# A change to a kernel

A Trainium2 kernel in raw Bass. Each change is traced through the code before it is run; then its result is given, and at the end why.

## The inputs

From the reference program:

~~~python
kernel_name = 'mk_gnn_ffn_d2_gnn_r8_8fb75c'
~~~

The reference program's inputs, by name, type and shape:

~~~text
x: float32 [1250, 512]
src: int32 [20000]
dst: int32 [20000]
edge_weight: float32 [20000]
L0_gnn_eps: float32 []
L0_gnn_W1: float32 [512, 1024]
L0_gnn_b1: float32 [1024]
L0_gnn_g1: float32 [1024]
L0_gnn_be1: float32 [1024]
L0_gnn_W2: float32 [1024, 512]
L0_gnn_b2: float32 [512]
L0_gnn_g2: float32 [512]
L0_gnn_be2: float32 [512]
L0_ffn_gate_w: float32 [1, 512, 8]
L0_ffn_experts: float32 [8, 512, 512]
L1_gnn_weight: float32 [512, 512]
L1_ffn_rw: float32 [7, 512]
L1_ffn_rb: float32 [7]
L1_ffn_w1: float32 [8, 512, 2048]
L1_ffn_b1: float32 [8, 2048]
L1_ffn_w2: float32 [8, 2048, 512]
L1_ffn_b2: float32 [8, 512]
~~~

## The kernel

This version passes the check below. Parts that the changes do not touch are left out, as marked.

~~~python
from contextlib import ExitStack
import numpy as np
import concourse.bass as bass
from concourse import mybir
F32 = mybir.dt.float32
F32R = mybir.dt.float32r
F16 = mybir.dt.float16
BF16 = mybir.dt.bfloat16
I32 = mybir.dt.int32
ACT = mybir.ActivationFunctionType
ALU = mybir.AluOpType
X = mybir.AxisListType.X
N = 1250
D = 512
TR = 125
NT = N // TR
EVEN_ROWS = 112
KD = D // 128
EDGES = 20000
EB = 125
NB = EDGES // EB
EQ = NB // 2
WIN = 32
NW = -(-N // WIN)
NC = NT * 128
ND = NW * WIN
SLOTS = 4
GROUP = NW // NT
KEY = 2048
HID0 = 1024
KH0 = HID0 // 128
NE = 8
TOP = N // NE
PLACES = 160
NP = NE * PLACES
# ... lines 36 to 42 stand in the diff
SINKHORN = 8
BLOCKS = [(0, 418), (418, 834), (834, 1250)]
BW = 418
TBLOCKS = [(0, 418), (418, 836), (836, 1250)]
TBW = 418
SHIFTS = [26, 22, 18, 14, 10, 6, 2, 0]
HIGH = 5
DG_TOP, DG_STEP, DG_FIRST, DG_END = 0, 8, 16, 18
C_ID, C_ONE, C_BLK, C_TRI, C_LSEL, C_LONE, C_ROW = 0, 128, 256, 384, 512, 536, 539
C_I32, C_W2K, C_BLKNO, C_PLACE, C_FIRST, C_MASK, C_FAR, C_I10 = 540, 572, 612, 772, 780, 788, 868, 869
C_Q = C_I10 + NC
C_G = C_Q + 128
C_TOKEN = C_G + NG
C_END = C_TOKEN + 2 * NT
def shape_constants():
    c = np.zeros((128, C_END), np.float32)
    p = np.arange(128)
    c[:, C_ID:C_ID + 128] = np.eye(128)
    c[:, C_ONE:C_ONE + 128] = 1
    c[:, C_BLK:C_BLK + 128] = p[:, None] // 16 == p[None] // 16
    c[:, C_TRI:C_TRI + 128] = p[:, None] <= p[None]
    for depth in range(3):
        for e in range(NE):
            node, bit = 2**depth - 1 + (e >> (3 - depth)), (e >> (2 - depth)) & 1
            c[node, C_LSEL + 8 * depth + e] = 1 if bit else -1
            c[e, C_LONE + depth] = 0 if bit else 1
    c[:, C_ROW] = p
    c[:, C_I32:C_I32 + WIN] = np.arange(WIN)
    c[:, C_W2K:C_W2K + NW] = KEY * np.arange(NW)
    c[:, C_BLKNO:C_BLKNO + NB] = (2 * np.arange(EQ)[None] + np.arange(2)[:, None]).reshape(-1)
    c[:, C_PLACE:C_PLACE + NE] = PLACES * np.arange(NE)
    c[:, C_FIRST:C_FIRST + NE] = p[:, None] == 16 * np.arange(NE)
    c[:, C_MASK:C_MASK + NE * NT] = np.arange(NE * NT) % NT != 0
    c[:, C_FAR] = FAR + p
    i10 = np.full((NT, 128), -1.0)
    i10[:, :TR] = np.arange(N).reshape(NT, TR)
    c[:, C_I10:C_Q] = i10.reshape(-1)
    c[:, C_Q:C_G] = np.arange(128)
    c[:, C_G:C_TOKEN] = np.arange(NG)
    token = TR * np.arange(NT)[None] + p[:, None]
    c[:, C_TOKEN:] = np.stack([token // 128 * 128 - NOBODY, token % 128], 2).reshape(128, 2 * NT)
    digits = np.zeros((128, DG_END), np.float32)
    tried = np.zeros((128, len(SHIFTS) + 1), np.float32)
    for r, s in enumerate(SHIFTS):
        limit = 4 if r == len(SHIFTS) - 1 else 16
        used = p % 16 < limit - 1
        tried[:, r] = np.where(used, (p % 16 + 1) * 2.0**s, 0)
        digits[:, DG_TOP + r] = np.where(used, TOP, 2 * N)
# ... lines 91 to 96 left out
REG = X_AT + NT * D * 4
A1_END = REG + NT * ND * 4
XN_AT = REG + 6 * NT * ND + 2 * NT * D * 4 + 2 * KD * N * 4 + 4096
A0_BYTES = NT * ND * 2
ROWS = NT * D * 4
COLS = KD * N * 4
# ... lines 103 to 115 left out
        self.engine, self.semaphore, self.n = None, semaphore, 0
    def on(self, engine):
        self.engine = engine
        return self
    def mark(self, ins):
        ins.then_inc(self.semaphore, 1)
        self.n += 1
        return self.n
    def wait(self, n=None):
        self.engine.wait_ge(self.semaphore, self.n if n is None else n)
    def then(self, ins):
        n = self.mark(ins)
        self.wait()
        return n
# ... lines 130 to 134 left out
def phase_edges(nc, sem, g):
    room = Room(nc, g.scratch_at)
# ... lines 137 to 184 left out
    with nc.Block() as block:
        @block.sync
        def _(sp):
            for to, of in loads:
                sp.dma_start(to, of).then_inc(loaded, 16)
            sp.dma_start(i10f[:, :], g.consts_d[:, C_I10:C_Q]).then_inc(i10_loaded, 16)
# ... lines 191 to 197 left out
        def _(v):
# ... lines 199 to 207 left out
            s.mark(v.scalar_tensor_tensor(out=keyrem[:, 0, :], in0=win_i[:, :], scalar=float(KEY),
                                          in1=raw_i[:, 0, :], op0=ALU.mult, op1=ALU.add))
# ... lines 210 to 213 left out
            for a in range(4):
                at.spread = s.mark(v.tensor_scalar(spread[:, a, :], g.ones[0:EQ, 0:NW], extent[:, a:a + 1], None,
                                                   ALU.mult))
# ... lines 217 to 228 left out
            s.then(v.tensor_scalar(meets1[:, :], ext[:, 0], g.rowno[0:NW, :], None, ALU.is_le))
            s.then(v.scalar_tensor_tensor(out=meets[:, :], in0=ext[:, 1], scalar=g.rowno[0:NW, :],
                                          in1=meets1[:, :], op0=ALU.is_ge, op1=ALU.mult))
            s.mark(v.scalar_tensor_tensor(out=pick[:, 0, :], in0=meets[:, :], scalar=-256.0,
                                          in1=g.blkno[0:NW, :], op0=ALU.mult, op1=ALU.add))
            s.then(v.tensor_tensor(pick[:, 1, :], meets[:, :], g.blkno[0:NW, :], ALU.mult))
            s.mark(v.tensor_reduce(ends[:, 0:1], pick[:, 0, :], X, ALU.min))
            s.then(v.tensor_reduce(ends[:, 1:2], pick[:, 1, :], X, ALU.max))
            s.mark(v.tensor_scalar(lohi[:, 0:1], ends[:, 0:1], 256.0, float(NB - 1), ALU.add, ALU.min))
# ... lines 238 to 242 left out
            s.then(v.tensor_tensor(d[:, :, 0, :], rem16[:, :, :],
                                   iota16[:, :].unsqueeze(1).to_broadcast(shape), ALU.is_equal))
            s.mark(v.tensor_tensor(d[:, :, 3, :], d[:, :, 0, :], parts[:, :, 2:3].to_broadcast(shape), ALU.mult))
            for c in range(2):
                v.wait_ge(part_spread, c + 1)
                s.mark(v.tensor_tensor(d[:, :, 1 + c, :], d[:, :, 0, :], part16[:, c, :, :], ALU.mult))
# ... lines 249 to 285 left out
def phase_adjacency(nc, sem, g):
    room = Room(nc, g.scratch_at)
    S = room("src_onehot", [EB, SLOTS, NC], BF16)
# ... lines 289 to 312 left out
    with nc.Block() as block:
        @block.vector
        def _(v):
# ... lines 316 to 320 left out
            for w in range(NW):
                i, j = divmod(w, GROUP)
                lo, hi = bounds[j]
                for p in range(PAIRS):
                    v.wait_ge(used, w * PAIRS + p + 1)
                    for u in (2 * p, 2 * p + 1):
                        ins = v.tensor_scalar(S[:, u, :], g.i10[:, :], float(KEY * w),
                                              g.key[:, bass.ds(lo + u, 1)], ALU.add, ALU.is_equal)
                    ins.then_inc(made, 1)
                with v.Fori(lo + SLOTS, hi) as b:
                    v.wait_ge(more_used, v.snap(n))
                    v.tensor_scalar(S_more[:, :], g.i10[:, :], float(KEY * w), g.key[:, bass.ds(b, 1)],
                                    ALU.add, ALU.is_equal).then_inc(more_made, 1)
# ... lines 334 to 418 left out
class NormSteps:
# ... lines 420 to 423 left out
    def step(self, i):
# ... lines 425 to 430 left out
        if 0 <= i - self.LAG < NT:
# ... lines 432 to 435 left out
            v.scalar_tensor_tensor(out=g.shift[:, t:t + 1], in0=g.meanvar[:, t, 0:1], scalar=-1.0,
                                   in1=g.rstd[:, t:t + 1], op0=ALU.mult, op1=ALU.mult).then_inc(self.sems.ready, 1)
# ... lines 438 to 456 left out
def bn_scale_shift(v, s, g, var, dev, n, mean, var_ap, bias, gamma, beta, scale, shift, scratch):
# ... lines 458 to 462 left out
    s.then(v.tensor_tensor(scale, scratch[3], gamma, ALU.mult))
    s.then(v.tensor_tensor(scratch[1], scratch[1], scale, ALU.mult))
def phase_gnn0(nc, sem, g):
# ... lines 466 to 469 left out
    R = g.rows_cut
# ... lines 471 to 473 left out
    W2_first = Room(nc, A1_END + A0_BYTES + 8 * 4096)("W2_cut_first", [128, 2, 2, D], F32R)
    W2_rest = Room(nc, A1_END + A0_BYTES + 2 * ROWS + COLS)("W2_cut_rest", [128, KH0 - 2, 2, D], F32R)
    room = Room(nc, A1_END + 2 * COLS)
# ... lines 477 to 479 left out
    cut = sem("g0_cut")
# ... lines 481 to 524 left out
    with nc.Block() as block:
# ... lines 526 to 539 left out
        def _(q):
# ... lines 541 to 547 left out
            q.tensor_tensor(g.gate_part[:, :, :], by_tile, g.rstd[:, :].unsqueeze(2).to_broadcast(shape),
                            ALU.mult).then_inc(gate_step, 1)
            q.tensor_tensor(g.gate_base[:, :, :], g.shift[:, :].unsqueeze(2).to_broadcast(shape),
                            gate_sum.unsqueeze(1).to_broadcast(shape), ALU.mult).then_inc(gate_step, 1)
# ... lines 552 to 670 left out
        def _(v):
# ... lines 672 to 718 left out
            v.scalar_tensor_tensor(out=g.shift[:, :], in0=g.meanvar[:, :, 0], scalar=-1.0, in1=g.rstd[:, :],
                                   op0=ALU.mult, op1=ALU.mult).then_inc(shifted, 1)
# ... lines 721 to 723 left out
            for t in range(NT):
                v.wait_ge(r_lo, t + 1)
                v.wait_ge(residual, t + 1)
                v.tensor_scalar(g.xn[:, t, :], g.xn[:, t, :], g.eps0[0:TR, :], None, ALU.mult).then_inc(scaled, 1)
# ... lines 728 to 763 left out
    def produce(t, i, out):
        c = slice(i * TR, (i + 1) * TR)
        for k in range(KD):
            ins = cut_products(t, out, (g.gthi[:, k, c], g.gtlo[:, k, c]),
                               (g.WThi[:, k, :], g.WTlo[:, k, :]), k == 0, k == KD - 1)
        return ins
    return produce
def turn_groups():
    return [(t, c, min(4, NT - c)) for t in range(NT) for c in range(t, NT, 4)]
TURNS = len(turn_groups())
TURNS_IN_SINKHORN = SINKHORN + 2
assert TURNS == TURNS_IN_SINKHORN + len(SHIFTS)
def turn_bank(i):
    return 2 * (i % 3) if i < TURNS_IN_SINKHORN else 5
def turn_tensor(t, g, turned, moved, i):
    r, c0, n = turn_groups()[i]
    if i >= TURNS_IN_SINKHORN:
        t.wait_ge(moved, 2 * i)
    elif i >= 3:
        t.wait_ge(moved, 2 * (i - 2))
    for j in range(n):
        t.transpose(g.psum[0:TR, turn_bank(i), j * TR:(j + 1) * TR],
                    g.A1T[0:TR, c0 + j, r * TR:(r + 1) * TR], g.ident[0:TR, 0:TR])
        ins = t.transpose(g.psum[0:TR, turn_bank(i) + 1, j * TR:(j + 1) * TR],
                          g.A1T[0:TR, r, (c0 + j) * TR:(c0 + j + 1) * TR], g.ident[0:TR, 0:TR])
    ins.then_inc(turned, 1)
def turn_scalar(a, g, turned, moved, i):
    r, c0, n = turn_groups()[i]
    a.wait_ge(turned, i + 1)
    a.activation(g.A1T[0:TR, r, c0 * TR:(c0 + n) * TR], g.psum[0:TR, turn_bank(i), 0:n * TR],
                 ACT.Copy).then_inc(moved, 1)
    a.wait_ge(moved, 2 * i + 1)
    a.activation(g.A1T[0:TR, c0:c0 + n, r * TR:(r + 1) * TR],
                 g.psum[0:TR, turn_bank(i) + 1, 0:n * TR].rearrange("p (c w) -> p c w", c=n),
                 ACT.Copy).then_inc(moved, 1)
def phase_route(nc, sem, g, produce, rows):
    room = Room(nc, g.route_at)
    gT = g.gT
    P16 = room("plan_sixteen_times", [TR, NT, NE, 16], F32)
    above_c = room("above_candidate", [128, N], F32)
    assert room.next <= g.route_end
    room = Room(nc, g.route_at2)
    gates = room("gates", [TR, NT, NE], F32)
    gate_shift = room("gate_shift", [TR, NT, NE], F32)
    tables = room("place_tables", [128, C_END - C_Q], F32)
    tables16 = room("place_tables_bf16", [128, C_TOKEN - C_Q], BF16)
    hot_place = room("place_onehot", [TR, NT, 128], BF16)
    hot_group = room("group_onehot", [TR, NT, NG], BF16)
    token_part = room("token_by_group", [TR, NT, NG, 2], BF16)
    token = room("token_of_place_f32", [128, NG], F32)
    place_i = room("place_i", [TR, NT], I32)
    digits_i = room("place_digits_i", [TR, 2, NT], I32)
    digits = room("place_digits", [TR, 2, NT], BF16)
    plan = room("plan", [TR, NT, NE], F32)
    rank, chosen = (room(name, [TR, NE, NT], F32) for name in ("rank", "chosen"))
    above, equal, active = (room(name, [TR, NE, NT], BF16) for name in ("above", "equal", "active"))
    ident16, ones16, upto16, blk16 = (room(name, [128, 128], BF16) for name in (
        "identity_bf16", "ones_bf16", "upto_bf16", "groups_bf16"))
    step16 = room("digit_steps_bf16", [128, DG_END - DG_STEP], BF16)
    small = Room(nc, g.route_small)
    colsum = small("colsum", [TR, NE], F32)
    rcol = small("rcol", [TR, NE], F32)
    rowsum = small("rowsum", [TR, NT], F32)
    rrow = small("rrow", [TR, NT], F32)
    bits = small("threshold_bits", [128, 1], I32)
    low_bits = small("threshold_low_bits", [128, 1], I32)
    cand = small("candidate_bits", [128, 1], I32)
    count = small("count", [128, 1], F32)
    enough = small("enough", [128, 1], BF16)
    diag = small("threshold_diag", [128, NE], F32)
    need = small("need", [TR, NE], F32)
    place = small("place", [TR, NT], F32)
    is_out = small("is_out", [TR, NT], F32)
    at = Record()
    at.tried = [None] * len(SHIFTS)
    produced = sem("c_produced")
    added = sem("c_added")
    stats = g.norm.next_rows()
    normed = sem("c_normed")
    gated = sem("r_gated")
    copied = sem("r_copied")
    to_sum = sem("r_to_sum")
    moved = sem("r_moved")
    to_count = sem("r_to_count")
    counted = sem("r_counted")
    back = sem("r_back")
    applied = sem("r_applied")
    turned_a = sem("r_turned_a")
    moved_a = sem("r_moved_a")
    tables_in = sem("r_tables_in")
    tables_cut = sem("r_tables_cut")
    w_hi = sem("r_w_hi")
    w_lo = sem("r_w_lo")
    V = g.psum[:, 0:5, 0:2 * TR]
    by_expert = plan[:, :, :].rearrange("p t e -> p e t")
    def flat(ap):
        return ap.rearrange("p e t -> p (e t)")
    def make_bf16(v, s):
        for to, of in ((ident16, g.ident), (ones16, g.ones), (blk16, g.blk16)):
            s.mark(v.tensor_copy(to[:, :], of))
        s.mark(v.tensor_tensor(upto16[:, :], g.upto, g.ones, ALU.subtract))
        at.steps_made = s.mark(v.tensor_copy(step16[:, :], g.digits[:, DG_STEP:DG_END]))
    with nc.Block() as block:
        @block.vector
        def _(v):
            s = g.steps.on(v)
            lo, hi = BLOCKS[0]
            for d in range(KD // 2, KD):
                at.scaled = s.mark(v.tensor_scalar(g.yT[:, d, lo:hi], g.yT[:, d, lo:hi], g.bn.scale[:, d:d + 1],
                                                   g.bn.shift[:, d:d + 1], ALU.mult, ALU.add))
# ... lines 874 to 898 left out
            s.mark(v.tensor_tensor(gates[:, :, :], gates[:, :, :], g.rstd[:, :].unsqueeze(2).to_broadcast(shape),
                                   ALU.mult))
            s.then(v.tensor_tensor(gate_shift[:, :, :], g.shift[:, :].unsqueeze(2).to_broadcast(shape),
                                   g.x_gates[:, NT * NE:(NT + 1) * NE].unsqueeze(1).to_broadcast(shape), ALU.mult))
            s.then(v.tensor_tensor(gates[:, :, :], gates[:, :, :], gate_shift[:, :, :], ALU.add))
            s.then(v.tensor_scalar(plan[:, :, :], gates[:, :, :], FLOOR, None, ALU.max))
            for i in range(SINKHORN):
# ... lines 906 to 909 left out
                s.then(v.tensor_tensor(plan[:, :, :], plan[:, :, :], rcol[:, :].unsqueeze(1).to_broadcast([TR, NT, NE]),
                                       ALU.mult))
                s.then(v.tensor_reduce(rowsum[:, :], plan[:, :, :], X, ALU.add))
                s.then(v.reciprocal(rrow[:, :], rowsum[:, :]))
                s.then(v.tensor_tensor(plan[:, :, :], plan[:, :, :], rrow[:, :].unsqueeze(2).to_broadcast([TR, NT, NE]),
                                       ALU.mult))
# ... lines 916 to 918 left out
            for r, shift in enumerate(SHIFTS):
# ... lines 920 to 930 left out
                v.tensor_scalar(enough[:, :], count[:, :], g.digits[:, DG_TOP + r:DG_TOP + r + 1], float(2**shift),
                                ALU.is_ge, ALU.mult).then_inc(to_count, 1)
# ... lines 933 to 936 left out
            at.threshold = s.mark(v.tensor_scalar(diag[:, :], g.first16[:, :], bits[:, :].bitcast(F32), None, ALU.mult))
            v.wait_ge(back, 1)
            least = g.psum[0:TR, 7, 0:NE].unsqueeze(2).to_broadcast([TR, NE, NT])
            s.mark(v.tensor_tensor(above[:, :, :], by_expert, least, ALU.is_gt))
            at.compared = s.mark(v.tensor_tensor(equal[:, :, :], by_expert, least, ALU.is_equal))
            v.wait_ge(back, 2)
            s.mark(v.tensor_reduce(need[:, :], g.psum[0:TR, 7, 0:NE * NT].rearrange("p (e t) -> p e t", e=NE),
                                   X, ALU.add))
            def running():
                s.then(v.tensor_tensor_scan(flat(rank[:, :, :]), g.not_first_tile[0:TR, :],
                                            g.psum[0:TR, 6, 0:NE * NT], 0.0, ALU.mult, ALU.add))
                s.then(v.tensor_tensor(flat(rank[:, :, :]), flat(rank[:, :, :]), g.psum[0:TR, 5, 0:NE * NT],
                                       ALU.add))
            running()
            s.then(v.tensor_scalar(need[:, :], need[:, :], -1.0, float(TOP), ALU.mult, ALU.add))
            s.then(v.tensor_tensor(rank[:, :, :], rank[:, :, :], need[:, :].unsqueeze(2).to_broadcast([TR, NE, NT]),
                                   ALU.is_le))
            s.then(v.tensor_tensor(rank[:, :, :], rank[:, :, :], equal[:, :, :], ALU.mult))
            s.then(v.tensor_tensor(chosen[:, :, :], above[:, :, :], rank[:, :, :], ALU.add))
            at.active = s.mark(v.scalar_tensor_tensor(out=active[:, :, :], in0=by_expert, scalar=0.5,
                                                      in1=chosen[:, :, :], op0=ALU.is_gt, op1=ALU.mult))
            s.then(v.tensor_reduce(is_out[:, :], chosen[:, :, :].rearrange("p e t -> p t e"), X, ALU.add))
            s.then(v.tensor_scalar(is_out[:, :], is_out[:, :], 1.0, None, ALU.add))
            s.then(v.reciprocal(is_out[:, :], is_out[:, :]))
            v.wait_ge(back, 3)
            running()
            s.then(v.tensor_tensor(rank[:, :, :], rank[:, :, :],
                                   g.place0[0:TR, :].unsqueeze(2).to_broadcast([TR, NE, NT]), ALU.add))
            s.then(v.tensor_tensor(rank[:, :, :], rank[:, :, :], active[:, :, :], ALU.mult))
            s.then(v.tensor_reduce(place[:, :], rank[:, :, :].rearrange("p e t -> p t e"), X, ALU.max))
            s.then(v.tensor_scalar(place_i[:, :], place[:, :], -1.0, None, ALU.add))
            s.mark(v.tensor_single_scalar(digits_i[:, 0, :], place_i[:, :], 127, ALU.bitwise_and))
            s.then(v.tensor_single_scalar(digits_i[:, 1, :], place_i[:, :], 7, ALU.logical_shift_right))
            s.then(v.tensor_copy(digits[:, :, :], digits_i[:, :, :]))
            v.wait_ge(tables_cut, 1)
            s.then(v.tensor_tensor(hot_group[:, :, :], digits[:, 1, :].unsqueeze(2).to_broadcast([TR, NT, NG]),
                                   tables16[0:TR, C_G - C_Q:C_TOKEN - C_Q].unsqueeze(1).to_broadcast([TR, NT, NG]),
                                   ALU.is_equal))
            numbers = tables[0:TR, C_TOKEN - C_Q:].rearrange("p (t a) -> p t a", a=2)
            s.mark(v.tensor_tensor(token_part[:, :, :, :], hot_group[:, :, :].unsqueeze(3).to_broadcast([TR, NT, NG, 2]),
                                   numbers.unsqueeze(2).to_broadcast([TR, NT, NG, 2]), ALU.mult))
            at.hot = s.mark(v.tensor_tensor(hot_place[:, :, :], digits[:, 0, :].unsqueeze(2).to_broadcast([TR, NT, 128]),
                                            tables16[0:TR, 0:128].unsqueeze(1).to_broadcast([TR, NT, 128]),
                                            ALU.is_equal))
            s.mark(v.scalar_tensor_tensor(out=g.share[:, :], in0=place[:, :], scalar=1.0, in1=is_out[:, :],
                                          op0=ALU.min, op1=ALU.mult))
            v.wait_ge(back, 4)
            s.then(v.tensor_reduce(token[:, :], g.psum[:, 0, 0:2 * NG].rearrange("p (g a) -> p g a", a=2),
                                   X, ALU.add))
            s.mark(v.tensor_scalar(g.token_of[:, :], token[:, :], float(NOBODY), float(N - 1), ALU.add, ALU.min))
            s.mark(v.tensor_scalar(g.owner_of[:, :], token[:, :], float(NOBODY), None, ALU.add))
        @block.tensor
        def _(t):
            def gate_part(j):
                b, d = divmod(j, KD)
                lo, hi = BLOCKS[b]
                ins = t.matmul(g.psum[0:NE, 4 + b, 0:hi - lo], g.gate[:, d, :], g.yT[:, d, lo:hi],
                               start=d == 0, stop=d == KD - 1)
                if d == KD - 1:
                    ins.then_inc(gated, 1)
            def gate_turn(b):
                t.wait_ge(copied, b + 1)
                for i in ((0, 1, 2), (3, 4, 5), (6, 7, 8, 9))[b]:
                    ins = t.transpose(g.psum[0:TR, 7, i * NE:(i + 1) * NE], gT[:, i * TR:(i + 1) * TR],
                                      g.ident[0:NE, 0:NE])
                return ins
            for i in range(NT):
                if i == 0:
                    t.wait_ge(g.steps.semaphore, at.applied)
                    t.wait_ge(applied, 2)
                elif i in (3, 6):
                    t.wait_ge(applied, 2 + KD * (i // 3))
                if i >= 4:
                    t.wait_ge(added, i - 3)
                produce(t, i, g.psum[0:TR, i % 4, :]).then_inc(produced, 1)
                if 3 <= i < 9:
                    gate_part(2 * i - 6)
                    gate_part(2 * i - 5)
            gate_turn(0)
            gate_turn(1)
            gate_turn(2).then_inc(moved, 1)
            t.wait_ge(added, NT)
            turn_tensor(t, g, turned_a, moved_a, 0)
            for i in range(SINKHORN):
                t.wait_ge(to_sum, i + 1)
                t.matmul(g.psum[0:TR, 6, 0:NE], g.ones[0:TR, 0:TR], colsum[:, :], start=True,
                         stop=True).then_inc(moved, 1)
                turn_tensor(t, g, turned_a, moved_a, 1 + i)
            turn_tensor(t, g, turned_a, moved_a, 1 + SINKHORN)
            t.wait_ge(g.steps.semaphore, at.steps_made)
            for c in range(2):
                t.matmul(g.psum[:, 7, 16 + c:17 + c], ident16[:, :],
                         step16[:, DG_FIRST - DG_STEP + c:DG_FIRST - DG_STEP + c + 1], start=c == 0, stop=False,
                         skip_group_check=True)
            t.wait_ge(g.steps.semaphore, at.planned)
            t.wait_ge(moved_a, 2 * TURNS_IN_SINKHORN)
            for i in range(NT):
                ins = t.transpose(g.psum[:, i // 2, i % 2 * TR:(i % 2 + 1) * TR],
                                  P16[:, i, :, :].rearrange("p e c -> p (e c)"), g.ident[0:TR, 0:TR])
            ins.then_inc(moved, 1)
# ... lines 1037 to 1057 left out
            t.wait_ge(g.steps.semaphore, at.hot)
            for i in range(NT):
                ins = t.matmul(g.psum[:, 0, 0:2 * NG], hot_place[:, i, :],
                               token_part[:, i, :, :].rearrange("p g a -> p (g a)"), start=i == 0, stop=i == NT - 1)
            ins.then_inc(back, 1)
        @block.scalar
        def _(a):
            def apply(b, d):
                lo, hi = BLOCKS[b]
                a.activation(g.yT[:, d, lo:hi], g.yT[:, d, lo:hi], ACT.Relu, bias=g.bn.shift[:, d:d + 1],
                             scale=g.bn.scale[:, d:d + 1]).then_inc(applied, 1)
            def cut_w(e, k):
                a.wait_ge(g.w_loaded[e], 16)
                a.activation((g.ewhi0, g.ewhi1)[e][:, k, :], g.eraw[:, e, k, :], ACT.Copy).then_inc(w_hi, 1)
            for d in range(KD // 2):
                apply(0, d)
            for d in range(KD):
                apply(1, d)
            for i in range(NT + 2):
                j = i - 2
                if i < NT:
                    deviation(a, g, stats, i)
                if i in (1, 2):
                    apply(2, 2 * i - 2)
                    apply(2, 2 * i - 1)
                if 0 <= j < NT:
                    a.wait_ge(stats.ready, stats.after(j))
                    norm_rows(a, g, rows, j).then_inc(normed, 1)
                if i in (3, 5, 7):
                    b = (i - 3) // 2
                    lo, hi = BLOCKS[b]
                    a.wait_ge(gated, b + 1)
                    a.activation(gT[:, lo:hi], g.psum[0:NE, 4 + b, 0:hi - lo], ACT.Copy).then_inc(copied, 1)
            for i in range(TURNS):
                turn_scalar(a, g, turned_a, moved_a, i)
                if i < 2 * KD:
                    cut_w(i // KD, i % KD)
        @block.gpsimd
        def _(q):
            q.wait_ge(tables_in, 16)
            q.tensor_copy(tables16[:, :], tables[:, 0:C_TOKEN - C_Q]).then_inc(tables_cut, 1)
        @block.sync
        def _(sp):
            for e in range(2):
                sp.dma_start(g.eraw[:, e], g.experts[e].rearrange("(k p) d -> p k d", p=128)).then_inc(
                    g.w_loaded[e], 16)
            sp.dma_start(tables[:, :], g.consts_d[:, C_Q:C_END]).then_inc(tables_in, 16)
# ... lines 1105 to 1110 stand in the diff
                    g.w_loaded[e], 16)
class Gather1:
    RING = 3
    def __init__(self, sem, g):
        self.g = g
        self.hi_cut = sem("g1_hi")
        self.lo_cut = sem("g1_lo")
        self.used = sem("g1_used")
        self.summed = sem("g1_summed")
        self.t_hi = sem("g1_thi")
        self.t_lo = sem("g1_tlo")
        self.order = [(b, k) for b in range(3) for k in range(NT)]
    def scalar_chunk(self, a, i):
        g, (b, k) = self.g, self.order[i]
        lo, hi = BLOCKS[b]
        if i >= self.RING:
            a.wait_ge(self.used, i - self.RING + 1)
        a.activation(g.a1hi[:, i % self.RING, 0:hi - lo], g.A1T[0:TR, k, lo:hi], ACT.Copy).then_inc(self.hi_cut, 1)
    def scalar_drain(self, a, b):
        g, (lo, hi) = self.g, BLOCKS[b]
        a.wait_ge(self.summed, b + 1)
        for d in range(KD):
            a.activation(g.gthi[:, d, lo:hi], g.psum[:, b % 2 * 4 + d, 0:hi - lo], ACT.Copy).then_inc(self.t_hi, 1)
    def scalar_rest(self, a):
        for i in range(NT, 3 * NT):
            if i % NT == 2:
                self.scalar_drain(a, i // NT - 1)
            self.scalar_chunk(a, i)
        self.scalar_drain(a, 2)
    def vector_chunk(self, v, i):
        g, (b, k) = self.g, self.order[i]
        lo, hi = BLOCKS[b]
        v.wait_ge(self.hi_cut, i + 1)
        v.tensor_tensor(g.a1lo[:, i % self.RING, 0:hi - lo], g.A1T[0:TR, k, lo:hi],
                        g.a1hi[:, i % self.RING, 0:hi - lo].bitcast(F32), ALU.subtract).then_inc(self.lo_cut, 1)
    def vector_drain(self, v, b):
        g, (lo, hi) = self.g, BLOCKS[b]
        for d in range(KD):
            v.wait_ge(self.t_hi, b * KD + d + 1)
            v.tensor_tensor(g.gtlo[:, d, lo:hi], g.psum[:, b % 2 * 4 + d, 0:hi - lo],
                            g.gthi[:, d, lo:hi].bitcast(F32), ALU.subtract).then_inc(self.t_lo, 1)
    def vector_rest(self, v):
        for i in range(NT, 3 * NT):
            if i % NT == 3:
                self.vector_drain(v, i // NT - 1)
            self.vector_chunk(v, i)
        self.vector_drain(v, 2)
    def tensor(self, t, rows_cut):
        g = self.g
        for i, (b, k) in enumerate(self.order):
            lo, hi = BLOCKS[b]
            if b == 0:
                t.wait_ge(rows_cut, k + 1)
            if k == 0 and b == 2:
                t.wait_ge(self.t_lo, KD)
            t.wait_ge(self.lo_cut, i + 1)
            for d in range(KD):
                f = slice(d * 128, (d + 1) * 128)
                ins = cut_products(t, g.psum[:, b % 2 * 4 + d, 0:hi - lo], (g.r1hi[:, k, f], g.r1lo[:, k, f]),
                                   (g.a1hi[:, i % self.RING, 0:hi - lo], g.a1lo[:, i % self.RING, 0:hi - lo]),
                                   k == 0, k == NT - 1)
            ins.then_inc(self.used, 1)
            if k == NT - 1:
                t.matmul(g.psum[:, b % 2 * 4 + 3, 0:2], g.zeros[:, :], g.zeros[:, 0:2], start=False,
                         stop=True, skip_group_check=True).then_inc(self.summed, 1)
def phase_experts(nc, sem, g):
    turned = sem("x_turned")
    x_hi = sem("x_hi")
    x_lo = sem("x_lo")
    w_hi = sem("x_whi")
    w_lo = sem("x_wlo")
    summed = sem("x_summed")
    copied = sem("x_copied")
    stored = [sem("x_stored0"), sem("x_stored1"), sem("x_stored2"), sem("x_stored3")]
    fetched = [sem(f"x_fetched{i}") for i in range(NT // 2)]
    back = [sem(f"x_back{i}") for i in range(NG // 2 + 1)]
    owners_out = sem("x_owners_out")
    owners_in = sem("x_owners_in")
    added = sem("x_added")
    stats = g.norm.next_rows()
    normed = sem("x_normed")
    r_hi = sem("x_rhi")
    r_lo = sem("x_rlo")
    w2_in = sem("x_w")
    wt = sem("x_wt")
    wt_hi = sem("x_wt_hi")
    wt_lo = sem("x_wt_lo")
    gather = Gather1(sem, g)
    def arrival(i):
        return i if i < 2 else 1 + i // 2
    def cut_buffers(e):
        return (g.ewhi0, g.ewlo0) if e % 2 == 0 else (g.ewhi1, g.ewlo1)
# ... lines 1203 to 1209 stand in the diff
                                     bounds_check=N - 1, oob_is_err=False).then_inc(back[arrival(i)], 16)
            for i in range(NG // 2 + 1):
                q.wait_ge(back[i], 16 if i < 2 else 32)
            q.wait_ge(owners_in, 16)
            for c in range(2 * NE):
# ... lines 1215 to 1221 stand in the diff
                         allow_slow_non_contiguous=True).then_inc(owners_out, 16)
            sp.wait_ge(owners_out, 16)
            sp.dma_start(g.owner_by_chunk[:, :], g.owner_d.rearrange("(c p) a -> p (c a)", p=CH),
                         allow_slow_non_contiguous=True).then_inc(owners_in, 16)
            for c in range(2 * NE):
                if c % 2 == 0 and 4 <= c // 2 + 3 < NE:
                    e = c // 2 + 3
                    sp.wait_ge(w_lo, e - 3)
                    sp.dma_start(g.eraw[:, e % 2], g.experts[e].rearrange("(k p) d -> p k d", p=128)).then_inc(
                        g.w_loaded[e % 2], 16)
                if c == NG:
                    sp.wait_ge(x_lo, NG)
# ... lines 1234 to 1240 stand in the diff
                                 token_rows[lo:hi, t:t + 2, :]).then_inc(fetched[t // 2], 16)
        @block.scalar
        def _(a):
            def cut_w(e):
                a.wait_ge(g.w_loaded[e % 2], 16 * (e // 2 + 1))
                a.wait_ge(summed, 2 * (e - 1))
                a.activation(cut_buffers(e)[0][:, :, :], g.eraw[:, e % 2], ACT.Copy).then_inc(w_hi, 1)
            def cut_x(i):
                a.wait_ge(turned, i + 1)
                a.activation(g.gxhi[:, :, i * 128:(i + 1) * 128],
                             g.psum[:, i % 4, :].rearrange("p (k c) -> p k c", k=KD), ACT.Copy).then_inc(x_hi, 1)
            cut_x(0)
            cut_x(1)
            for e in range(NE):
                if 1 <= e < NE - 1:
                    cut_w(e + 1)
                for h in range(2):
                    c = 2 * e + h
                    a.wait_ge(summed, c + 1)
                    if c >= 4:
                        a.wait_ge(stored[c % 4], 16 * (c // 4))
                    a.activation(g.y_rows[:, c % 4, :], g.psum[0:CH, 4 + c % 4, :], ACT.Copy).then_inc(copied, 1)
                    if c + 2 < NG:
                        cut_x(c + 2)
            for k in range(KD):
                a.wait_ge(wt, k + 1)
                a.activation(g.WThi[:, k, :], g.psum[:, k, :], ACT.Copy).then_inc(wt_hi, 1)
            for t in range(NT + 2):
                if t >= 2:
                    a.wait_ge(stats.ready, stats.after(t - 2))
                    norm_rows(a, g, g.xn1, t - 2).then_inc(normed, 1)
                    a.wait_ge(normed, t - 1)
                    a.activation(g.r1hi[:, t - 2, :], g.xn1[:, t - 2, :], ACT.Copy).then_inc(r_hi, 1)
                    gather.scalar_chunk(a, t - 2)
                if t < NT:
                    deviation(a, g, stats, t)
            gather.scalar_rest(a)
        @block.vector
        def _(v):
            def cut_w(e):
                hi, lo = cut_buffers(e)
                v.wait_ge(w_hi, e - 1)
                v.tensor_tensor(lo[:, :, :], g.eraw[:, e % 2], hi[:, :, :].bitcast(F32),
                                ALU.subtract).then_inc(w_lo, 1)
            s = g.steps.on(v)
            def cut_x(i):
# ... lines 1287 to 1292 left out
            for e in range(NE):
                if 1 <= e < NE - 1:
                    cut_w(e + 1)
                for i in (2 * e + 2, 2 * e + 3):
                    if i < NG:
# ... lines 1298 to 1303 left out
            for t in range(NT + 3):
                if t < NT:
                    v.wait_ge(fetched[t // 2], 32)
                    v.scalar_tensor_tensor(out=g.x_rows[:, t, :], in0=g.fetched_rows[:, t, :],
                                           scalar=g.share[:, t:t + 1], in1=g.x_rows[:, t, :],
                                           op0=ALU.mult, op1=ALU.add).then_inc(added, 1)
# ... lines 1310 to 1318 left out
        def _(t):
# ... lines 1320 to 1329 left out
            for e in range(NE):
# ... lines 1331 to 1333 left out
                for h in range(2):
# ... lines 1335 to 1344 left out
                    if c + 2 < NG:
# ... lines 1346 to 1360 left out
def tree_buffers(nc, g, low, middle, high):
    room = Room(nc, low)
    xf_at = room.next
    g.xf = room("f_xT", [128, KD, NPAD], F32)
    over = Room(nc, xf_at)
    g.w2hi = over("w2_hi", [128, 2, 2, D], F32R)
    g.w2lo = over("w2_lo", [128, 2, 2, D], F32R)
    g.b2b = over("b2_by_token", [128, 2, D], F32)
    room.next = max(room.next, over.next)
# ... lines 1370 to 1381 left out
    room = Room(nc, middle)
# ... lines 1383 to 1385 left out
    g.hhi = room("hidden_hi", [128, 4, N], F32R)
    hidden_at = room.next
    g.hlo = room("hidden_lo", [128, 4, N], F32R)
    g.hid = Room(nc, hidden_at)("hidden", [128, 4, N], F32)
    g.middle_end = room.next
    room = Room(nc, high)
    g.raw1 = room("w1_raw", [128, KD, 256], F32)
    raw2_at = room.next
    g.raw2 = room("w2_raw", [128, 2, D], F32)
# ... lines 1395 to 1400 left out
    g.node_z = room("node_z", [7, N], F32)
# ... lines 1402 to 1405 left out
def phase_tree(nc, sem, g, produce, rows):
# ... lines 1407 to 1450 left out
    PRODUCTS = counts("D B1 C1 A1 A2 E B2 A3 B3 A4 F B4 A5 B5 C2 A6")
# ... lines 1452 to 1515 left out
    with nc.Block() as block:
# ... lines 1517 to 1552 left out
        def _(q):
# ... lines 1554 to 1589 left out
            q.tensor_tensor(g.pairs[:, :, :].rearrange("p t (n b) -> p t n b", n=2),
                            g.branch[:, :, :, 0:1].to_broadcast([TR, NT, 2, 2]), by_node[:, :, 1:3, :],
                            ALU.mult).then_inc(leaf_step, 1)
            q.wait_ge(leaf_step, 1)
            q.tensor_tensor(g.leaf[:, :, :].rearrange("p t (n b) -> p t n b", n=4),
                            g.pairs[:, :, :].unsqueeze(3).to_broadcast([TR, NT, 4, 2]), by_node[:, :, 3:7, :],
                            ALU.mult).then_inc(leaf_made, 1)
# ... lines 1597 to 1599 left out
        def _(a):
# ... lines 1601 to 1699 left out
            for G in range(1, GROUPS):
                copy(G, "P6", "D", 0, 1, BX)
# ... lines 1702 to 1890 left out
        def _(v):
# ... lines 1892 to 1959 left out
            def add_b2(Q):
# ... lines 1961 to 1966 left out
                for i in B2_TILES[Q % 4]:
# ... lines 1968 to 1971 left out
                    v.scalar_tensor_tensor(out=g.x_rows[:, i, :], in0=g.b2b[0:TR, e % 2, :],
                                           scalar=g.leaf[:, i, e:e + 1], in1=g.x_rows[:, i, :],
                                           op0=ALU.mult, op1=ALU.add).then_inc(b2_added, 1)
            def add_y(Q, i):
# ... lines 1976 to 1981 left out
                v.scalar_tensor_tensor(out=g.x_rows[:, i, :], in0=g.psum[0:TR, i % Y_BANKS, :],
                                       scalar=g.leaf[:, i, e:e + 1], in1=g.x_rows[:, i, :],
                                       op0=ALU.mult, op1=ALU.add).then_inc(y_added, 1)
# ... lines 1985 to 1991 left out
            def less_both(to, a, b):
                v.scalar_tensor_tensor(out=to, in0=a, scalar=-1.0, in1=b, op0=ALU.mult,
# ... lines 1994 to 2002 left out
            v.memset(g.xf[:, :, N:NPAD], 0.0).then_inc(x_pad, 1)
# ... lines 2004 to 2141 left out
def gnn_ffn_kernel(nc, x, src, dst, edge_weight, gnn0_eps, gnn0_W1, gnn0_b1, gnn0_g1, gnn0_be1, gnn0_W2,
                   gnn0_b2, gnn0_g2, gnn0_be2, gate_w, experts, gnn1_weight, rw, rb, w1, b1, w2, b2,
                   consts_d, bits_d, out):
    with ExitStack() as ctx:
# ... lines 2146 to 2165 left out
        g.rowno = g.small[:, C_ROW:C_ROW + 1]
# ... lines 2167 to 2189 left out
        g.token_of = keep("token_of_place", [128, NG], I32)
        g.owner_of = keep("owner_of_place", [128, NG], I32)
# ... lines 2192 to 2203 left out
        bn.b = keep("bn_mean", [128, KH0], F32)
        bn.c = keep("bn_dev", [128, KH0], F32)
        bn.d = keep("bn_rdev", [128, KH0], F32)
        bn.scale = keep("bn_scale", [128, KH0], F32)
        bn.shift = keep("bn_shift", [128, KH0], F32)
        g.route_small = keep.next
        assert keep.next + 32 * 20 <= X_AT, keep.next
        g.x_rows = Room(nc, X_AT)("x_rows", [TR, NT, D], F32)
        room = Room(nc, REG)
        g.A1T = room("A1T", [128, NT, ND], F32)
        g.A0T = room("A0T", [128, NT, ND], BF16)
        g.D_all = room("dst_onehot", [EB, NB + SLOTS, 4, WIN], BF16)
        g.D_flat = g.D_all[:, :, :, :].rearrange("p b a w -> p (b a w)")
        g.i10 = room("i10", [EB, NC], F16)
        g.scratch_at = room.next
        g.xn = Room(nc, XN_AT)("xn", [TR, NT, D], F32)
        phase_edges(nc, sem, g)
        phase_adjacency(nc, sem, g)
        room = Room(nc, A1_END + A0_BYTES)
        g.rows_cut = room("xn_hi_lo", [TR, NT, 2, D], F32R)
        g.thi = room("hT_hi", [128, KD, N], F32R)
        g.tlo = room("hT_lo", [128, KD, N], F32R)
        g.a0chunk = room("A0_chunk", [TR, 2, BW], F32R)
        g.gate_part = room("gate_part", [TR, NT, NE], F32)
        assert room.next <= XN_AT
        g.h1 = Room(nc, A1_END)("h1", [128, KH0, N], F32)
        g.y_at = A1_END + A0_BYTES + 2 * ROWS
        g.yT = Room(nc, g.y_at)("yT", [128, KD, N], F32)
        g.W2_raw = Room(nc, XN_AT + 4096)("W2_raw", [128, KH0, D], F32)
        phase_gnn0(nc, sem, g)
        room = Room(nc, A1_END)
        g.eraw = room("expert_raw", [128, 2, KD, D], F32)
        g.ewhi0 = room("expert_hi0", [128, KD, D], F32R)
        g.ewlo0 = room("expert_lo0", [128, KD, D], F32R)
        places_at = room.next
        g.c_rows = room("c_rows", [TR, NT, D], F32)
        g.route_at, g.route_end, g.route_at2 = room.next, g.y_at, g.y_at
        assert room.next <= g.y_at
        room = Room(nc, g.y_at + COLS)
        g.gT = room("gates_T", [NE, N], F32)
        room = Room(nc, places_at)
        g.g_rows = room("rows_by_place", [128, NG, D], F32)
        fetched_at = room.next
        g.gxhi = room("xT_by_place_hi", [128, KD, NP], F32R)
        g.gxlo = room("xT_by_place_lo", [128, KD, NP], F32R)
        g.ewhi1 = room("expert_hi1", [128, KD, D], F32R)
        g.ewlo1 = room("expert_lo1", [128, KD, D], F32R)
# ... lines 2251 to 2257 stand in the diff
        phase_route(nc, sem, g, turn_y(g), g.c_rows)
        room = Room(nc, A1_END)
        g.xn1 = Room(nc, room.next)("d_rows", [TR, NT, D], F32)
        room.next += ROWS
        rows_end = room.next
        g.WThi = room("WT_hi", [128, KD, D], F32R)
        g.WTlo = room("WT_lo", [128, KD, D], F32R)
        g.gthi = room("aggT_hi", [128, KD, N], F32R)
        g.gtlo = room("aggT_lo", [128, KD, N], F32R)
        assert room.next >= fetched_at + ROWS
        g.r1hi = room("d_rows_hi", [TR, NT, D], F32R)
        f_rows_at = room.next - ROWS
        g.r1lo = room("d_rows_lo", [TR, NT, D], F32R)
        g.a1hi = room("A1_hi", [TR, 3, BW], F32R)
        g.a1lo = room("A1_lo", [TR, 3, BW], F32R)
        g.W_rows = Room(nc, places_at + KD * D * 4)("W_rows", [128, KD, D], F32)
        phase_experts(nc, sem, g)
        tree_buffers(nc, g, REG, rows_end, f_rows_at + ROWS)
        assert g.low_end <= rows_end and g.middle_end <= f_rows_at + ROWS
        f_rows = Room(nc, f_rows_at)("f_rows", [TR, NT, D], F32)
        phase_tree(nc, sem, g, project(g), f_rows)
def kernel(**inputs):
    import concourse.bacc as bacc
    from concourse.bass_utils import run_bass_kernel_spmd
    nc = bacc.Bacc("TRN2", target_bir_lowering=False, num_devices=1)
    names = {
        "gnn0_eps": "L0_gnn_eps", "gnn0_W1": "L0_gnn_W1", "gnn0_b1": "L0_gnn_b1", "gnn0_g1": "L0_gnn_g1",
        "gnn0_be1": "L0_gnn_be1", "gnn0_W2": "L0_gnn_W2", "gnn0_b2": "L0_gnn_b2", "gnn0_g2": "L0_gnn_g2",
        "gnn0_be2": "L0_gnn_be2", "gate_w": "L0_ffn_gate_w", "experts": "L0_ffn_experts",
        "gnn1_weight": "L1_gnn_weight", "rw": "L1_ffn_rw", "rb": "L1_ffn_rb", "w1": "L1_ffn_w1",
        "b1": "L1_ffn_b1", "w2": "L1_ffn_w2", "b2": "L1_ffn_b2",
    }
    consts, bits = shape_constants()
    arrays, drams = {}, {}
    for name in INPUTS:
        a = {"consts_d": consts, "bits_d": bits}.get(name)
        if a is None:
            a = np.ascontiguousarray(inputs[names.get(name, name)])
            a = a.reshape(1) if a.ndim == 0 else a
        arrays["in_" + name] = a
        drams[name] = nc.dram_tensor("in_" + name, a.shape, mybir.dt.from_np(a.dtype), kind="ExternalInput").ap()
    drams["out"] = nc.dram_tensor("out_rows", (N, D), F32, kind="ExternalOutput").ap()
    gnn_ffn_kernel(nc, **drams)
    got = run_bass_kernel_spmd(nc, [arrays], core_ids=[0])
    return got.results[0]["out_rows"]
~~~

## The check

Each version is built for the chip and then run in the instruction-level simulator with its race detector on. The run must end, and the outputs must be finite and agree with the reference within bounds. A version can fail by a data race, a semaphore race, a deadlock, NaN or inf, wrong values, a read of memory that it has not written, or a refusal by the build. The simulator fills memory that was never written with NaN and refuses most reads of bytes that still belong to an earlier tile.

## Change 1, to the kernel above

~~~diff
--- before.py
+++ after.py
@@ -36,7 +36,7 @@
 CH = PLACES // 2
 NG = NP // 128
 FAR = 3000
-NOBODY = 2048
+NOBODY = NG * 128
 HID1 = 2048
 EPS = 1e-5
 FLOOR = 1e-10
@@ -1105,6 +1105,7 @@
             for t in range(NT):
                 sp.wait_ge(normed, t + 1)
                 sp.dma_start(g.c_d[t * TR:(t + 1) * TR, :], g.c_rows[:, t, :]).then_inc(g.c_stored, 16)
+            sp.dma_start(g.c_d[N:NOBODY + 1, :], g.c_rows[0:NOBODY + 1 - N, 0, :]).then_inc(g.c_stored, 16)
             for e in range(2):
                 sp.wait_ge(w_lo, len(SHIFTS) * (e + 1))
                 sp.dma_start(g.eraw[:, e], g.experts[e + 2].rearrange("(k p) d -> p k d", p=128)).then_inc(
@@ -1203,7 +1204,7 @@
     with nc.Block() as block:
         @block.gpsimd
         def _(q):
-            q.wait_ge(g.c_stored, 16 * NT)
+            q.wait_ge(g.c_stored, 16 * (NT + 1))
             for i in range(NG):
                 q.indirect_dma_start(g.g_rows[:, i, :], None, g.c_d[:, :],
                                      bass.IndirectOffsetOnAxis(ap=g.token_of[:, i:i + 1], axis=0),
@@ -1215,7 +1216,7 @@
                 q.wait_ge(copied, c + 1)
                 q.indirect_dma_start(g.c_d[:, :], bass.IndirectOffsetOnAxis(ap=g.owner_by_chunk[:, c:c + 1], axis=0),
                                      g.y_rows[:, c % 4, :], None,
-                                     bounds_check=N - 1, oob_is_err=False).then_inc(stored[c % 4], 16)
+                                     bounds_check=NOBODY, oob_is_err=False).then_inc(stored[c % 4], 16)
         @block.sync
         def _(sp):
             sp.dma_start(g.owner_d.rearrange("(g p) a -> p (g a)", p=128), g.owner_of[:, :],
@@ -1234,7 +1235,7 @@
                     sp.dma_start(g.W_rows[:, :, :], g.gnn1_weight.rearrange("(o p) d -> p o d", p=128)).then_inc(w2_in, 16)
             for i in range(4):
                 sp.wait_ge(stored[i], 16 * 4)
-            token_rows = g.c_d.rearrange("(t p) d -> p t d", p=TR)
+            token_rows = g.c_d[0:N, :].rearrange("(t p) d -> p t d", p=TR)
             for t in range(0, NT, 2):
                 for lo, hi in ((0, EVEN_ROWS), (EVEN_ROWS, TR)):
                     sp.dma_start(g.fetched_rows[lo:hi, t:t + 2, :],
@@ -2251,7 +2252,7 @@
         g.route_at2 = room.next
         g.y_rows = room("expert_results", [CH, 4, D], F32)
         g.fetched_rows = Room(nc, fetched_at)("fetched_rows", [TR, NT, D], F32)
-        g.c_d = nc.dram_tensor("c_rows_d", (N, D), F32).ap()
+        g.c_d = nc.dram_tensor("c_rows_d", (NOBODY + 1, D), F32).ap()
         g.owner_d = nc.dram_tensor("owner_of_place_d", (NP, 1), I32).ap()
         g.w_loaded = [sem("expert_loaded0"), sem("expert_loaded1")]
         g.c_stored = sem("c_stored")
~~~

### Trace

1. The hunks in order.
 - `NOBODY` goes from 2048 to `NG * 128`. It feeds the token constants, `token_of` and `owner_of`.
 - The SP queue of `phase_route` gains one store into `c_d[N:NOBODY + 1, :]`, raising `c_stored`.
 - The gpsimd wait rises from `16 * NT` to `16 * (NT + 1)`.
 - The scatter's `bounds_check` goes from `N - 1` to `NOBODY`.
 - `token_rows` is cut to `c_d[0:N, :]`.
 - `c_d` grows from N to `NOBODY + 1` rows.

2. Constants. `PLACES = 160`, `NE = 8`, so `NP = 1280`, `NG = 10`, `NOBODY = 1280`. `NG` stands two lines above its new use. Does the encoding still hold in bf16? The high part is `token // 128 * 128 - NOBODY`: -1280 for token 0, -640 for token 640, -128 for token 1249. All are small multiples of 128 and exact. The low part is at most 127, also exact. Adding 1280 restores the token, so occupied places keep their numbers.

3. An empty place sums to 0. `token_of` is min(0 + 1280, 1249) = 1249, a legal row. `owner_of` is 1280. Formerly 2048 exceeded `bounds_check` 1249 and the write was skipped. Now 1280 passes `bounds_check=NOBODY`, and row 1280 exists in a tensor of 1281 rows. Nothing is out of bounds, but the write now happens.

4. The added store. Destination rows 1250 to 1280 are 31 rows; the source `c_rows[0:31, 0, :]` has 31 partitions by 512 fp32. The shapes match. The preceding loop has passed `sp.wait_ge(normed, 10)`, so tile 0 is written. The rows it fills are disjoint from the ten tile stores, which fill 0 to 1249.

5. Does `c_stored` count correctly? Eleven DMAs of 16 give 176, and the wait is `16 * 11` = 176. Several DMAs share the semaphore, but the full total needs every increment, so early engine completions cannot satisfy it. The gathers into `g_rows`, which overlays `c_rows`, start only after the new read of `c_rows` has completed. This closes both the overlay and the order of the row-1280 initialisation before every scatter.

6. Final readback. SP waits `stored[i]` at 64 for all four i; each receives four DMAs (c = i, i+4, i+8, i+12), so all sixteen scatters have landed. `c_d[0:N, :]` keeps 1250 = 10 * 125 rows, which the rearrange needs. Row 1280 is never read back, so its contents cannot alter the output. Its data come from a gathered row 1249 and are finite.

7. How many places are empty? `rank` is limited by `need`, which is `TOP` minus the count above, with `TOP = 156`; `active` can only remove more. The construction therefore fills at most 156 of each expert's 160 places. At least four are empty per expert, with ranks filled from the front, hence in the second chunk of 80. Chunks c = 1, 3, 5, up to 15 each carry at least four indices equal to 1280.

8. Are those scatters ordered? The issue is `q.wait_ge(copied, c + 1)` and then the DMA with `stored[c % 4]`. For c = 1 the wait is copied 2; for c = 3 it is copied 4. The scalar copy for c = 3 waits `summed` 4, with no `stored` wait because `c >= 4` is false. So no printed line makes scatter 3 wait for scatter 1. For c = 5 the scalar waits `stored[1]` at 16, ordering 5 after 1; c = 7 waits `stored[3]` at 16. At the tail, c = 13 follows 9, and c = 15 follows 11; 13 and 15 are again not ordered.

9. Does one gpsimd queue settle it? The Trainium skill's DMA page says two DMAs through the same engine are not ordered in their writes; only the completion semaphore orders them. Scatters 1 and 3 therefore both write DRAM row 1280 unordered. Formerly their live rows were separate tokens per expert or, for a token chosen twice, governed by the single maximal place, and empties wrote nothing.

10. Within a single scatter row 1280 is also repeated. The same page says indices must be unique within one DMA and one writer's data survives. Since the row is unread, this alone gives no wrong value.

11. Ranking. Values, counts, shapes and bounds all close. The unordered writes of row 1280 by scatters 1 and 3 occur on every input and are a data race if the detector resolves indirect rows. The doubt is whether it orders DMAs of one queue or sees only the pattern. The forecast is a data race in DRAM.

Verdict before the run: it fails with a data race (chance of passing: 37 in 100).

### Result

The version failed with a data race.

~~~text
RaceCondition: Single-core race (core 0)
WRITE(c_rows_d) without proper synchronization with prior op WRITE(c_rows_d) that updates x_stored0 to 16, but this WRITE only waited on x_stored0 >= 0. Both are SDMA packets (numbered per (queue, engine) ring, over the whole run, in the order their producers registered them): prior is packets on SWDGE queue 0 (qPoolDynamic) engines 12,13,14,15 (#10 on engine 0); current is packets on SWDGE queue 0 (qPoolDynamic) engines 0,1,2,3,4,5,6,7,8,9,10,11,12,13,14,15 (#11 on engine 0): the two DMAs spray these bytes over their engines differently (or the simulator does not know which engine moves which [cut]
Prior Instruction I-9750 :  PL DMACopy out=[dt.float32@c_rows_d_set:[[512, 1281], [1, 512]]] in=[dt.float32@expert_results_8806_set:[[2048, 80], [1, 512]], dt.int32@owner_by_chunk_66_set:[[16, 80], [1, 1]], R[Pool_val_1280_9748]] queue=qPoolDynamic mode=Copy oob_is_err=False cce_op=AluOpType.bypass single_packet=False ant_dge_precooked=False  update:S[x_stored0]+=16
Current Instruction I-9754 :  PL DMACopy out=[dt.float32@c_rows_d_set:[[512, 1281], [1, 512]]] in=[dt.float32@expert_results_8806_set+512:[[2048, 80], [1, 512]], dt.int32@owner_by_chunk_66_set+1:[[16, 80], [1, 1]], R[Pool_val_1280_9752]] queue=qPoolDynamic mode=Copy oob_is_err=False cce_op=AluOpType.bypass single_packet=False ant_dge_precooked=False  update:S[x_stored1]+=16
~~~

## Why change 1 failed

Another version passed the same check. Against the failing version (the hunks that bear on the fault; 2 others are left out):

~~~diff
--- before.py
+++ after.py
@@ -811,6 +811,8 @@
     hot_group = room("group_onehot", [TR, NT, NG], BF16)
     token_part = room("token_by_group", [TR, NT, NG, 2], BF16)
     token = room("token_of_place_f32", [128, NG], F32)
+    spare = room("spare_row", [128, NG], F32)
+    vacant = room("vacant", [128, NG], F32)
     place_i = room("place_i", [TR, NT], I32)
     digits_i = room("place_digits_i", [TR, 2, NT], I32)
     digits = room("place_digits", [TR, 2, NT], BF16)
@@ -984,7 +986,11 @@
             s.then(v.tensor_reduce(token[:, :], g.psum[:, 0, 0:2 * NG].rearrange("p (g a) -> p g a", a=2),
                                    X, ALU.add))
             s.mark(v.tensor_scalar(g.token_of[:, :], token[:, :], float(NOBODY), float(N - 1), ALU.add, ALU.min))
-            s.mark(v.tensor_scalar(g.owner_of[:, :], token[:, :], float(NOBODY), None, ALU.add))
+            s.mark(v.tensor_scalar(spare[:, :], tables[:, C_G - C_Q:C_TOKEN - C_Q], 128.0, g.rowno[:, :], ALU.mult, ALU.add))
+            s.then(v.tensor_scalar(vacant[:, :], token[:, :], 0.0, None, ALU.is_equal))
+            s.then(v.tensor_tensor(spare[:, :], spare[:, :], vacant[:, :], ALU.mult))
+            s.mark(v.scalar_tensor_tensor(out=g.owner_of[:, :], in0=token[:, :], scalar=float(NOBODY), in1=spare[:, :],
+                                          op0=ALU.add, op1=ALU.add))
         @block.tensor
         def _(t):
             def gate_part(j):
@@ -1216,7 +1223,7 @@
                 q.wait_ge(copied, c + 1)
                 q.indirect_dma_start(g.c_d[:, :], bass.IndirectOffsetOnAxis(ap=g.owner_by_chunk[:, c:c + 1], axis=0),
                                      g.y_rows[:, c % 4, :], None,
-                                     bounds_check=NOBODY, oob_is_err=False).then_inc(stored[c % 4], 16)
+                                     bounds_check=NOBODY + NP - 1, oob_is_err=False).then_inc(stored[c % 4], 16)
         @block.sync
         def _(sp):
             sp.dma_start(g.owner_d.rearrange("(g p) a -> p (g a)", p=128), g.owner_of[:, :],
@@ -2252,7 +2259,7 @@
         g.route_at2 = room.next
         g.y_rows = room("expert_results", [CH, 4, D], F32)
         g.fetched_rows = Room(nc, fetched_at)("fetched_rows", [TR, NT, D], F32)
-        g.c_d = nc.dram_tensor("c_rows_d", (NOBODY + 1, D), F32).ap()
+        g.c_d = nc.dram_tensor("c_rows_d", (NOBODY + NP, D), F32).ap()
         g.owner_d = nc.dram_tensor("owner_of_place_d", (NP, 1), I32).ap()
         g.w_loaded = [sem("expert_loaded0"), sem("expert_loaded1")]
         g.c_stored = sem("c_stored")
~~~

The rule comes from the message: two writes of the same bytes of `c_rows_d` need a wait between them, even on one SWDGE queue; here the DMAs also spray those bytes over their engines differently.

An empty place sums to 0 in `token`, so the failing version gives it `owner_of` = 1280. With `bounds_check=NOBODY` that index is written instead of skipped, so every empty place writes row 1280. The two instructions read `owner_by_chunk` at offsets 0 and 1, so they are scatters c = 0 and c = 1. Scatter 1 has only `q.wait_ge(copied, c + 1)`, and nothing before it waits on `stored[0]`: the first such wait is the scalar copy's for c = 4. Eighty partitions over 16 engines are 5 each, so engines 12 to 15 are likely partitions 60 to 79: expert 0's empty tail, with chunk 1 likely empty throughout.

The same scatters stand in the first kernel, protected by `NOBODY` = 2048 against `bounds_check=N - 1`, which drops empty places.

The repair adds 128 * group + row for vacant places, giving owners 1280 to 2559, all different. `c_d` and `bounds_check` grow to fit. This cures the overlap.

On a chip only row 1280 is contested. The gathers stop at row 1249 and `token_rows` ends at N, so the code shows the result unharmed: only the checker objects (not run).

The trace in hindsight. The forecast was right. Steps 8 and 9 decided it: no wait on `stored` between neighbouring scatters, and one queue does not order their writes. Step 11 names "scatters 1 and 3"; the reported pair is scatters 0 and 1. Step 7 is incomplete: at most 156 active places is a ceiling, and `is_gt` 0.5 can leave far fewer, so chunk 0 also had empty places here. The four guaranteed in each second chunk stand. Its "filled from the front" rests on left-out counting lines. Step 11's doubt is settled: the detector reports particular engines for the prior scatter's bytes, and it does not order these two DMAs merely for sharing a queue. The constants, row counts and the 176 total recount correctly.

To carry over. When a change turns skipped scatter indices into writes to one dummy row, check every pair of scatters that can be in flight together for a completion wait, even if the row is never read and they share a queue.
